# Slot placement of the second-layer sum pipeline (split of x2 and the diagonal tile, summing matmul, store into S) on the Tensor, Scalar and Vector engines

A Trainium2 kernel in raw Bass, reviewed for correctness before it was run.

## The reference

~~~python
import numpy as np
import jax
import jax.numpy as jnp
def _softmax(x, axis=-1):
    return jax.nn.softmax(x, axis=axis)
def _gelu(x):
    return jax.nn.gelu(x, approximate=True)
def _silu(x):
    return jax.nn.silu(x)
def _sigmoid(x):
    return jax.nn.sigmoid(x)
def _layernorm(x, axis=-1, eps=1e-05):
    m = jnp.mean(x, axis=axis, keepdims=True)
    v = jnp.var(x, axis=axis, keepdims=True)
    return (x - m) / jnp.sqrt(v + eps)
def _scatter_add(tgt, idx, src, axis=0):
    return tgt.at[idx].add(src)
def _segment_sum(src, seg, n):
    return jax.ops.segment_sum(src, seg, n)
kernel_name = 'mk_rec_standalone_d1_rec_r8_0b0195'
def setup_inputs(seed: int=0):
    np.random.seed(seed)
    _w = jnp.asarray
    def _rec_inputs():
        import jax
        import jax.numpy as jnp
        _rk = jax.random.key(seed)
        r_inputs = -0.000849101 + 1.0004 * jax.random.normal(jax.random.fold_in(_rk, 1), (512, 39, 16), jnp.float32)
        return r_inputs
    r_inputs = _rec_inputs()
    def _L0_rec_setup():
        import jax, jax.numpy as jnp
        import numpy as np
        B, F0, D = (256, 39, 16)
        CROSS = [128, 128, 128]
        key = jax.random.key(seed)
        k0, k1, k2, k3 = jax.random.split(key, 4)
        inputs = jax.random.normal(k0, (B, F0, D), dtype=jnp.float32)
        f0 = jax.random.normal(k1, (F0 * F0, CROSS[0]), dtype=jnp.float32) * 0.05
        f1 = jax.random.normal(k2, (CROSS[0] * F0, CROSS[1]), dtype=jnp.float32) * 0.05
        f2 = jax.random.normal(k3, (CROSS[1] * F0, CROSS[2]), dtype=jnp.float32) * 0.05
        return {'inputs': inputs, 'f0': f0, 'f1': f1, 'f2': f2}
    _L0_rec_all = _L0_rec_setup()
    _L0_rec_in = {k: v for k, v in _L0_rec_all.items() if k in ('f0', 'f1', 'f2')}
    del _L0_rec_all
    return {'r_inputs': r_inputs, 'L0_rec_f0': _L0_rec_in['f0'], 'L0_rec_f1': _L0_rec_in['f1'], 'L0_rec_f2': _L0_rec_in['f2']}
def reference(r_inputs, L0_rec_f0, L0_rec_f1, L0_rec_f2):
    import jax
    import jax.numpy as jnp
    def _L0_rec_ref(inputs, f0, f1, f2):
        import jax, jax.numpy as jnp
        import numpy as np
        B, F0, D = (256, 39, 16)
        CROSS = [128, 128, 128]
        filters = [f0, f1, f2]
        x0 = inputs
        xk = inputs
        outs = []
        for W in filters:
            b, f, d = x0.shape
            g = xk.shape[1]
            z = jnp.einsum('bfd,bgd->bfgd', x0, xk).reshape(b, f * g, d)
            cur = jnp.einsum('bpd,pm->bmd', z, W)
            outs.append(cur)
            xk = cur
        result = jnp.concatenate(outs, axis=1)
        return jnp.sum(result, axis=-1)
    y = _L0_rec_ref(r_inputs, L0_rec_f0, L0_rec_f1, L0_rec_f2)
    return y
_drawn_inputs = setup_inputs
def setup_inputs(seed=0):
    import zlib
    import numpy as np
    out = dict(_drawn_inputs(seed))
    spreads = {}
    factors = {}
    for name, (base, spread) in spreads.items():
        noise = np.random.default_rng([zlib.crc32(name.encode()), seed]).standard_normal(out[name].shape)
        drawn = base * np.exp(spread * noise) if base else spread * noise
        out[name] = jnp.asarray(drawn.astype(out[name].dtype))
    for name, factor in factors.items():
        out[name] = (out[name] * factor).astype(out[name].dtype)
    return out
~~~

## The kernel before

This version passed the check below.

~~~python
from contextlib import ExitStack
import concourse.bass as bass
from concourse import mybir
ALU = mybir.AluOpType
ACT = mybir.ActivationFunctionType
F32 = mybir.dt.float32
F32R = mybir.dt.float32r
AX_X = mybir.AxisListType.X
B, F, D, M = 512, 39, 16, 128
N = B * D
P = 128
CHUNK = 512
CHUNKS = N // CHUNK
TILE = 128
TPC = CHUNK // TILE
BT = TILE // D
BC = CHUNK // D
SHIFTS = F // 2 + 1
SPT = P // F
ROWS = SPT * F
PT = -(-SHIFTS // SPT)
F1 = F + 1
GF = 4
FV = 16
VG = [(f, GF) for f in range(0, FV, GF)]
SG = [(f, min(GF, F - f)) for f in range(FV, F, GF)]
NV, NS = len(VG), len(SG)
NG = NV + NS
IS_V = [0, 1, 0, 1, 0, 1, 0, 1, 0, 0]
GROUPS = []
for v in IS_V:
    GROUPS.append((v, sum(1 for k, _ in GROUPS if k == v)))
V_BANK = [0, 1, 2, 0, 1, 2, 0, 1]
S_BANK = [0, 1, 2, 0, 1, 2] * 2
RING = 3
ZR = 2
Z_AFTER = [0, 1, 2, 4, 5, 6, 8]
ZH_AFTER = [1, 3, 4, 7, 9, 10, 13]
ZL_AFTER = [1, 2, 4, 5, 6, 8, 9]
L1_AFTER = [4, 5, 6, 8, 9, 10, 12]
SUM_AFTER = 7
STORE_AFTER = 4
X1_AT = 5
X1H_AFTER = (TPC - 1) * NS + 1
STEPS = 6
PROD_FREE = [None, 1, 3, 2, 5, 4]
X1L_AFTER = (TPC - 1) * NV + 1
def rows_of(t):
    return F * min(SPT, SHIFTS - SPT * t)
def uses_back(places, i):
    return next(k for k in range(1, len(places) + 1) if places[(i - k) % len(places)] == places[i])
def cin(nc, xrows, xcols, xdiag, w0, w1, w2, yt):
    with ExitStack() as ctx:
        def sb(name, shape, dt=F32):
            return ctx.enter_context(nc.sbuf_tensor(name, shape, dt))
        def ps(name):
            return ctx.enter_context(nc.psum_tensor(name, [P, 512], F32))
        def sem(name):
            return ctx.enter_context(nc.semaphore(name))
        w1h = sb("w1h", [P, F * M], F32R)
        w1l = sb("w1l", [P, F * M], F32R)
        w2s = sb("w2s", [P, F * M])
        S = sb("S", [P, F1, B])
        early = S[:, :, :].rearrange("p f b -> p (f b)")
        w1raw = early[:, 0:F * M]
        w0pair = [early[0:ROWS, F * M + i * PT * M:F * M + (i + 1) * PT * M] for i in range(2)]
        w0sym = early[0:ROWS, F * M + 2 * PT * M:F * M + 3 * PT * M]
        w0h = sb("w0h", [ROWS, PT * M], F32R)
        w0l = sb("w0l", [ROWS, PT * M], F32R)
        xshift = [sb(f"xshift{t}", [ROWS, CHUNK]) for t in range(PT)]
        xbase = [sb(f"xbase{i}", [ROWS, CHUNK]) for i in range(2)]
        zh = [sb(f"zh{i}", [ROWS, CHUNK], F32R) for i in range(ZR)]
        zl = [sb(f"zl{i}", [ROWS, CHUNK], F32R) for i in range(ZR)]
        x1h = [sb(f"x1h{i}", [P, CHUNK], F32R) for i in range(2)]
        x1l = [sb(f"x1l{i}", [P, CHUNK], F32R) for i in range(2)]
        xcol = [sb(f"xcol{i}", [P, TPC * F]) for i in range(2)]
        xd = [sb(f"xd{i}", [P, BT * F1]) for i in range(2)]
        acc = [sb(f"acc{i}", [P, 2 * M]) for i in range(2)]
        acc_sum = sb("acc_sum", [P, M])
        prod0 = [sb(f"prod0{i}", [P, GF * M]) for i in range(2)]
        prod_rest = sb("prod_rest", [P, NS - 1, GF * M])
        q = [sb(f"q{i}", [P, M]) for i in range(2)]
        x2 = sb("x2", [P, M])
        x2h, x2l = sb("x2h", [P, M], F32R), sb("x2l", [P, M], F32R)
        xdh, xdl = sb("xdh", [P, BT * F1], F32R), sb("xdl", [P, BT * F1], F32R)
        y1 = sb("y1", [P, B])
        y3 = prod0[0][:, :]
        vbank = [ps(f"vbank{i}") for i in range(RING)]
        sbank = [ps(f"sbank{i}") for i in range(RING)]
        l1bank = ps("l1bank")
        Sbank = ps("Sbank")
        w0_loaded = sem("w0_loaded")
        w1_loaded = [sem(f"w1_loaded{i}") for i in range(NG)]
        w2_loaded = sem("w2_loaded")
        xshift_loaded = [sem(f"xshift_loaded{t}") for t in range(PT)]
        xbase_loaded = [sem(f"xbase_loaded{i}") for i in range(2)]
        xcol_loaded = [sem(f"xcol_loaded{i}") for i in range(2)]
        xd_loaded = [sem(f"xd_loaded{i}") for i in range(2)]
        w0sym_ready = sem("w0sym_ready")
        w0h_ready = sem("w0h_ready")
        w0l_ready = sem("w0l_ready")
        w1h_ready = sem("w1h_ready")
        w1l_ready = sem("w1l_ready")
        z_ready = sem("z_ready")
        zh_ready = sem("zh_ready")
        zl_ready = sem("zl_ready")
        l1_steps = sem("l1_steps")
        x1h_ready = sem("x1h_ready")
        x1l_ready = sem("x1l_ready")
        l1_free = sem("l1_free")
        v_full = sem("v_full")
        v_step = sem("v_step")
        sum_ready = sem("sum_ready")
        s_full = sem("s_full")
        s_done = sem("s_done")
        pool_step = sem("pool_step")
        q_ready = sem("q_ready")
        x2_ready = sem("x2_ready")
        dhead_ready = sem("dhead_ready")
        drest_ready = sem("drest_ready")
        S_full = sem("S_full")
        S_stored = sem("S_stored")
        y3_full = sem("y3_full")
        y3_ready = sem("y3_ready")
        y_stored = sem("y_stored")
        pieces = [VG[g] if v else SG[g] for v, g in GROUPS]
        def prod(j, g):
            return prod0[j % 2][:, :] if g == 0 else prod_rest[:, g - 1, :]
        def count(ck, per_chunk, more):
            return ck[0] * per_chunk + (ck[1] * per_chunk + more)
        def window(t, at):
            return bass.AP(xrows.tensor, at, [[N, rows_of(t) // F], [N, F], [1, CHUNK]])
        block = ctx.enter_context(nc.Block())
        @block.sync
        def _(sp):
            def at_column(ck, more):
                col = count(ck, CHUNK, more)
                return col if isinstance(col, int) else sp.snap(col)
            def load_shift(t, at):
                sp.dma_start(xshift[t][0:rows_of(t), :], window(t, at)).then_inc(xshift_loaded[t], 16)
            def load_base(par, ck):
                src = bass.AP(xrows.tensor, at_column(ck, 0), [[0, SPT], [N, F], [1, CHUNK]])
                sp.dma_start(xbase[par][:, :], src).then_inc(xbase_loaded[par], 16)
            def load_cols(par, ck):
                sp.dma_start(xcol[par][:, :], xcols[:, bass.ds(count(ck, TPC * F, 0), TPC * F)]) \
                  .then_inc(xcol_loaded[par], 16)
            def load_diag(par, tile):
                sp.dma_start(xd[par][:, :], xdiag[:, bass.ds(tile, BT * F1)]).then_inc(xd_loaded[par], 16)
            load_base(0, (0, 0))
            sp.dma_start(w0pair[0], w0[0, :, :]).then_inc(w0_loaded, 16)
            for t in range(2, PT, 2):
                load_shift(t, t * SPT * N)
            for i, (f, n) in enumerate(pieces):
                if i == NG // 2:
                    load_cols(0, (0, 0))
                if i % 2 == 0:
                    sp.dma_start(w1raw[:, f * M:(f + n) * M], w1[:, f * M:(f + n) * M]).then_inc(w1_loaded[i], 16)
            load_base(1, (1, 0))
            for t in range(PT):
                sp.wait_ge(l1_steps, t + 1)
                load_shift(t, t * SPT * N + CHUNK)
            load_cols(1, (1, 0))
            load_diag(0, 0)
            load_diag(1, BT * F1)
            sp.dma_start(w2s[:, :], w2[:, :]).then_inc(w2_loaded, 16)
            def chunk(ck, par, first=False, last=False, tail=False):
                if not first and not last:
                    sp.wait_ge(x2_ready, count(ck, TPC, 0))
                    load_cols(1 - par, (ck[0], ck[1] + 1))
                for j in range(TPC):
                    if not last and not tail:
                        if j == 0:
                            load_base(par, (ck[0], ck[1] + 2))
                        for t in range(PT):
                            if ZL_AFTER[t] // NV == j:
                                at = at_column((ck[0], ck[1] + 2), t * SPT * N)
                                sp.wait_ge(zl_ready, count(ck, PT, t + 1))
                                load_shift(t, at)
                    if not (first and j < 2):
                        sp.wait_ge(drest_ready, count(ck, TPC, j - 1))
                        load_diag(j % 2, count(ck, TPC * BT * F1, j * BT * F1))
            chunk((0, 0), 0, first=True)
            with sp.Fori(1, CHUNKS - 4, 2) as c:
                chunk((c, 0), 1)
                chunk((c, 1), 0)
            chunk((CHUNKS - 3, 0), 1)
            chunk((CHUNKS - 2, 0), 0, tail=True)
            chunk((CHUNKS - 1, 0), 1, last=True)
            sp.wait_ge(l1_free, CHUNKS)
            sp.dma_start(yt[0:M, :], y1[:, :]).then_inc(y_stored, 16)
            sp.wait_ge(S_stored, CHUNKS * TPC)
            sp.dma_start(yt[M:2 * M, :], S[:, F, :]).then_inc(y_stored, 16)
            sp.wait_ge(y3_ready, 1)
            sp.dma_start(yt[2 * M:3 * M, :], y3).then_inc(y_stored, 16)
            sp.wait_ge(y_stored, 3 * 16)
        @block.tensor
        def _(pe):
            def layer1_plain(t):
                r = rows_of(t)
                pe.wait_ge(z_ready, t + 1)
                pe.matmul(l1bank[:, :], w0sym[0:r, t * M:(t + 1) * M], xshift[t][0:r, :],
                          start=(t == 0), stop=(t == PT - 1)).then_inc(l1_steps, 1)
            def layer1(t, ck):
                r = rows_of(t)
                wc = slice(t * M, (t + 1) * M)
                pe.wait_ge(zl_ready, count(ck, PT, t + 1 - PT))
                h, l = zh[t % ZR][0:r, :], zl[t % ZR][0:r, :]
                pe.matmul(l1bank[:, :], w0h[0:r, wc], h, start=(t == 0), stop=False)
                pe.matmul(l1bank[:, :], w0h[0:r, wc], l, start=False, stop=False)
                pe.matmul(l1bank[:, :], w0l[0:r, wc], h, start=False, stop=(t == PT - 1)).then_inc(l1_steps, 1)
            def scores(ck, par, j, i, first):
                v, g = GROUPS[i]
                if v:
                    per, bank, places, full, (f, n) = NV, vbank, V_BANK, v_full, VG[g]
                else:
                    per, bank, places, full, (f, n) = NS, sbank, S_BANK, s_full, SG[g]
                g2 = per * (j % 2) + g
                back = uses_back(places, g2)
                if not (first and per * j + g < back):
                    past = per * j + g - back + 1
                    if v:
                        pe.wait_ge(v_step, count(ck, FV * TPC, GF * past))
                    else:
                        pe.wait_ge(s_done, count(ck, NS * TPC, past))
                out = bank[places[g2]][:, 0:n * M]
                cols = slice(j * TILE, (j + 1) * TILE)
                wc = slice(f * M, (f + n) * M)
                if first and j == 0:
                    pe.wait_ge(w1l_ready, i + 1)
                if i % 2 == 0:
                    pe.matmul(out, x1h[par][:, cols], w1h[:, wc], start=True, stop=False)
                    pe.matmul(out, x1h[par][:, cols], w1l[:, wc], start=False, stop=False)
                    if j == 0 and i == 0:
                        pe.wait_ge(x1l_ready, count(ck, 1, 1))
                    pe.matmul(out, x1l[par][:, cols], w1h[:, wc], start=False, stop=True).then_inc(full, 1)
                else:
                    pe.matmul(out, x1l[par][:, cols], w1h[:, wc], start=True, stop=False)
                    pe.matmul(out, x1h[par][:, cols], w1h[:, wc], start=False, stop=False)
                    pe.matmul(out, x1h[par][:, cols], w1l[:, wc], start=False, stop=True).then_inc(full, 1)
            def sum_d(ck, j, only=False):
                pe.wait_ge(drest_ready, count(ck, TPC, j + 1))
                if not only:
                    pe.wait_ge(S_stored, count(ck, TPC, j))
                out = Sbank[:, 0:BT * F1]
                pe.matmul(out, x2h[:, :], xdh[:, :], start=True, stop=False)
                pe.matmul(out, x2h[:, :], xdl[:, :], start=False, stop=False)
                pe.matmul(out, x2l[:, :], xdh[:, :], start=False, stop=True).then_inc(S_full, 1)
            def layer3(b0, b1, between=None):
                for f in range(F):
                    if between and f in between:
                        sum_d((CHUNKS - 1, 0), between[f])
                    mm = pe.matmul(l1bank[:, b0:b1], w2s[:, f * M:(f + 1) * M], S[:, f, b0:b1],
                                   start=(f == 0), stop=(f == F - 1))
                mm.then_inc(y3_full, 1)
            def chunk(ck, par, first=False, last=False):
                pe.wait_ge(x1h_ready, count(ck, 1, 1))
                for j in range(TPC):
                    for i, (v, g) in enumerate(GROUPS):
                        scores(ck, par, j, i, first)
                        if i == SUM_AFTER and not (first and j < 2):
                            sum_d(ck, j - 2, only=first and j == 2)
                        for t in range(PT):
                            if not last and v and L1_AFTER[t] == NV * j + g:
                                if t == 0 and first:
                                    pe.wait_ge(w0l_ready, 1)
                                if t == 0:
                                    pe.wait_ge(l1_free, count(ck, 1, 1))
                                layer1(t, (ck[0], ck[1] + 1))
            pe.wait_ge(w0sym_ready, 1)
            for t in range(PT):
                layer1_plain(t)
            chunk((0, 0), 0, first=True)
            with pe.Fori(1, CHUNKS - 2, 2) as c:
                chunk((c, 0), 1)
                chunk((c, 1), 0)
            chunk((CHUNKS - 1, 0), 1, last=True)
            pe.wait_ge(w2_loaded, 16)
            pe.wait_ge(S_stored, CHUNKS * TPC // 2)
            layer3(0, B // 2, between={F // 2: TPC - 2, F - F // 4: TPC - 1})
            pe.wait_ge(S_stored, CHUNKS * TPC)
            layer3(B // 2, B)
        @block.scalar
        def _(act):
            def split_x1(ck, par):
                act.wait_ge(l1_steps, count(ck, PT, PT))
                act.activation(x1h[par][:, :], l1bank[:, :], ACT.Copy).then_inc(x1h_ready, 1)
            def store_S(ck, j):
                act.wait_ge(S_full, count(ck, TPC, j + 1))
                act.activation(S[:, :, bass.ds(count(ck, BC, j * BT), BT)],
                               Sbank[:, 0:BT * F1].rearrange("p (b f) -> p f b", f=F1), ACT.Copy).then_inc(S_stored, 1)
            def heads(t, ck):
                r = rows_of(t)
                act.wait_ge(z_ready, count(ck, PT, t + 1))
                act.wait_ge(l1_steps, count(ck, PT, max(t - ZR + 1, 0)))
                act.activation(zh[t % ZR][0:r, :], xshift[t][0:r, :], ACT.Copy).then_inc(zh_ready, 1)
            def sum_heads(ck, j, only=False):
                act.wait_ge(xd_loaded[j % 2], count(ck, 16 * TPC // 2, 16 * (j // 2 + 1)))
                if not only:
                    act.wait_ge(S_full, count(ck, TPC, j))
                act.activation(xdh[:, :], xd[j % 2][:, :], ACT.Copy)
                act.wait_ge(x2_ready, count(ck, TPC, j + 1))
                act.activation(x2h[:, :], x2[:, :], ACT.Copy).then_inc(dhead_ready, 1)
            def chunk(ck, par, first=False, last=False):
                act.wait_ge(xcol_loaded[par], count(ck, 8, 8 if par else 16))
                for j in range(TPC):
                    for g, (f0, n) in enumerate(SG):
                        if g == 1 and not (first and j < 2):
                            act.wait_ge(q_ready, count(ck, TPC, j - 1))
                        if g > 0 and not (first and j < 1):
                            act.wait_ge(pool_step, count(ck, TPC * STEPS, (j - 1) * STEPS + PROD_FREE[g]))
                        act.wait_ge(s_full, count(ck, NS * TPC, NS * j + g + 1))
                        for i in range(n):
                            op = act.activation(prod(j, g)[:, i * M:(i + 1) * M],
                                                sbank[S_BANK[NS * (j % 2) + g]][:, i * M:(i + 1) * M], ACT.Copy,
                                                scale=xcol[par][:, j * F + f0 + i:j * F + f0 + i + 1])
                        op.then_inc(s_done, 1)
                        if g == STORE_AFTER and not (first and j < 2):
                            store_S(ck, j - 2)
                        if g == 5 and not (first and j == 0):
                            sum_heads(ck, j - 1, only=first and j == 1)
                        for t in range(PT):
                            if not last and ZH_AFTER[t] == NS * j + g:
                                heads(t, (ck[0], ck[1] + 1))
                        if not last and X1H_AFTER == NS * j + g:
                            split_x1((ck[0], ck[1] + 1), 1 - par)
            for t in (0, *range(1, PT, 2)):
                act.dma_start(xshift[t][0:rows_of(t), :], window(t, t * SPT * N)).then_inc(xshift_loaded[t], 16)
                if t == 0:
                    act.dma_start(w0pair[1], w0[1, :, :]).then_inc(w0_loaded, 16)
            for i, (f, n) in enumerate(pieces):
                if i % 2 == 1:
                    act.dma_start(w1raw[:, f * M:(f + n) * M], w1[:, f * M:(f + n) * M]).then_inc(w1_loaded[i], 16)
            for i, (f, n) in enumerate(pieces):
                act.wait_ge(w1_loaded[i], 16)
                act.activation(w1h[:, f * M:(f + n) * M], w1raw[:, f * M:(f + n) * M], ACT.Copy).then_inc(w1h_ready, 1)
                if i == X1_AT:
                    split_x1((0, 0), 0)
            act.wait_ge(w0sym_ready, 1)
            act.activation(w0h[:, :], w0sym, ACT.Copy).then_inc(w0h_ready, 1)
            chunk((0, 0), 0, first=True)
            with act.Fori(1, CHUNKS - 2, 2) as c:
                chunk((c, 0), 1)
                chunk((c, 1), 0)
            chunk((CHUNKS - 1, 0), 1, last=True)
            store_S((CHUNKS - 1, 0), TPC - 2)
            sum_heads((CHUNKS - 1, 0), TPC - 1)
            store_S((CHUNKS - 1, 0), TPC - 1)
            act.wait_ge(y3_full, 2)
            act.activation(y3, l1bank[:, :], ACT.Copy).then_inc(y3_ready, 1)
        @block.vector
        def _(dve):
            def products(t, ck, par):
                r = rows_of(t)
                if t == 0:
                    dve.wait_ge(xbase_loaded[par], count(ck, 8, 8 if par else 16))
                dve.wait_ge(xshift_loaded[t], count(ck, 16, 16))
                dve.tensor_tensor(xshift[t][0:r, :], xbase[par][0:r, :], xshift[t][0:r, :], ALU.mult).then_inc(z_ready, 1)
            def rests(t, ck):
                r = rows_of(t)
                dve.wait_ge(zh_ready, count(ck, PT, t + 1 - PT))
                dve.tensor_tensor(zl[t % ZR][0:r, :], xshift[t][0:r, :], zh[t % ZR][0:r, :].bitcast(F32), ALU.subtract) \
                   .then_inc(zl_ready, 1)
            def split_x1(ck, par):
                dve.wait_ge(x1h_ready, count(ck, 1, 1))
                dve.tensor_tensor(x1l[par][:, :], l1bank[:, :], x1h[par][:, :].bitcast(F32), ALU.subtract) \
                   .then_inc(x1l_ready, 1)
                dve.tensor_reduce(y1[:, bass.ds(count(ck, BC, 0), BC)],
                                  l1bank[:, :].rearrange("p (b d) -> p b d", d=D), AX_X, ALU.add).then_inc(l1_free, 1)
            def fold(ck, j):
                a = acc[j % 2]
                dve.wait_ge(v_step, count(ck, FV * TPC, FV * (j + 1)))
                dve.tensor_tensor(acc_sum[:, :], a[:, 0:M], a[:, M:2 * M], ALU.add).then_inc(sum_ready, 1)
            def finish_x2(ck, j):
                dve.wait_ge(sum_ready, count(ck, TPC, j + 1))
                dve.wait_ge(q_ready, count(ck, TPC, j + 1))
                dve.tensor_tensor(x2[:, :], acc_sum[:, :], q[j % 2][:, :], ALU.add).then_inc(x2_ready, 1)
            def sum_rests(ck, j):
                dve.wait_ge(dhead_ready, count(ck, TPC, j + 1))
                dve.tensor_tensor(xdl[:, :], xd[j % 2][:, :], xdh[:, :].bitcast(F32), ALU.subtract)
                dve.tensor_tensor(x2l[:, :], x2[:, :], x2h[:, :].bitcast(F32), ALU.subtract).then_inc(drest_ready, 1)
            def scale_and_sum(ck, par, j, g):
                f0, n = VG[g]
                bank = vbank[V_BANK[NV * (j % 2) + g]]
                dve.wait_ge(v_full, count(ck, NV * TPC, NV * j + g + 1))
                for i in range(n):
                    f = f0 + i
                    a = acc[j % 2][:, f % 2 * M:(f % 2 + 1) * M]
                    x = xcol[par][:, j * F + f:j * F + f + 1]
                    src = bank[:, i * M:(i + 1) * M]
                    if f < 2:
                        dve.tensor_scalar(a, src, x, None, ALU.mult).then_inc(v_step, 1)
                    else:
                        dve.wait_ge(v_step, count(ck, FV * TPC, FV * j + f - 1))
                        dve.scalar_tensor_tensor(a, src, x, a, ALU.mult, ALU.add).then_inc(v_step, 1)
            def chunk(ck, par, first=False, last=False):
                dve.wait_ge(xcol_loaded[par], count(ck, 8, 8 if par else 16))
                for j in range(TPC):
                    for g in range(NV):
                        scale_and_sum(ck, par, j, g)
                        if g == 1 and not (first and j < 2):
                            sum_rests(ck, j - 2)
                        if not (first and j == 0):
                            if g == 0:
                                fold(ck, j - 1)
                            if g == 2:
                                finish_x2(ck, j - 1)
                        for t in range(PT):
                            if not last and ZL_AFTER[t] == NV * j + g:
                                rests(t, (ck[0], ck[1] + 1))
                            if not last and Z_AFTER[t] == NV * j + g:
                                products(t, (ck[0], ck[1] + 1), 1 - par)
                        if not last and X1L_AFTER == NV * j + g:
                            split_x1((ck[0], ck[1] + 1), 1 - par)
            for t in range(PT):
                products(t, (0, 0), 0)
                if t == 0:
                    dve.wait_ge(w0_loaded, 32)
                    dve.tensor_tensor(w0sym, w0pair[0], w0pair[1], ALU.add).then_inc(w0sym_ready, 1)
            for i, (f, n) in enumerate(pieces):
                wc = slice(f * M, (f + n) * M)
                dve.wait_ge(w1h_ready, i + 1)
                dve.tensor_tensor(w1l[:, wc], w1raw[:, wc], w1h[:, wc].bitcast(F32), ALU.subtract).then_inc(w1l_ready, 1)
                if i == X1_AT:
                    split_x1((0, 0), 0)
            dve.wait_ge(w0h_ready, 1)
            dve.tensor_tensor(w0l[:, :], w0sym, w0h[:, :].bitcast(F32), ALU.subtract).then_inc(w0l_ready, 1)
            chunk((0, 0), 0, first=True)
            with dve.Fori(1, CHUNKS - 2, 2) as c:
                chunk((c, 0), 1)
                chunk((c, 1), 0)
            chunk((CHUNKS - 1, 0), 1, last=True)
            sum_rests((CHUNKS - 1, 0), TPC - 2)
            fold((CHUNKS - 1, 0), TPC - 1)
            finish_x2((CHUNKS - 1, 0), TPC - 1)
            sum_rests((CHUNKS - 1, 0), TPC - 1)
        @block.gpsimd
        def _(pool):
            def sum_products(ck, j, early=False):
                n = SG[-1][1] * M
                p = [prod(j, g) for g in range(NS)]
                H = GF * M // 2
                def wait_groups(k):
                    pool.wait_ge(s_done, count(ck, NS * TPC, NS * j + k))
                def add(out, a, b, after=None):
                    if after:
                        pool.wait_ge(pool_step, count(ck, TPC * STEPS, STEPS * j + after))
                    return pool.tensor_tensor(out, a, b, ALU.add)
                wait_groups(2)
                add(p[0], p[0], p[1]).then_inc(pool_step, 1)
                wait_groups(4)
                add(p[2], p[2], p[3]).then_inc(pool_step, 1)
                add(p[0], p[0], p[2], after=2).then_inc(pool_step, 1)
                wait_groups(6)
                add(p[4][:, 0:n], p[4][:, 0:n], p[5][:, 0:n]).then_inc(pool_step, 1)
                add(p[0], p[0], p[4], after=4).then_inc(pool_step, 1)
                add(p[0][:, 0:H], p[0][:, 0:H], p[0][:, H:2 * H], after=5).then_inc(pool_step, 1)
                if not early:
                    pool.wait_ge(x2_ready, count(ck, TPC, j - 1))
                pool.wait_ge(pool_step, count(ck, TPC * STEPS, STEPS * j + 6))
                add(q[j % 2][:, :], p[0][:, 0:M], p[0][:, M:2 * M]).then_inc(q_ready, 1)
            for j in range(TPC):
                sum_products((0, 0), j, early=j < 2)
            with pool.Fori(1, CHUNKS) as c:
                for j in range(TPC):
                    sum_products((c, 0), j)
_INS = ["xrows", "xcols", "xdiag", "w0", "w1", "w2"]
def kernel(r_inputs, L0_rec_f0, L0_rec_f1, L0_rec_f2):
    import numpy as np
    import concourse.bacc as bacc
    from concourse import mybir as mb
    from concourse.bass_utils import run_bass_kernel_spmd
    x = np.asarray(r_inputs)
    f0 = np.asarray(L0_rec_f0).reshape(F, F, M)
    rows = x.transpose(1, 0, 2).reshape(F, N)
    xrows = np.concatenate([rows, rows[:SHIFTS]], axis=0)
    tiles = x.transpose(0, 2, 1).reshape(N // TILE, TILE, F)
    xcols = tiles.transpose(1, 0, 2).reshape(TILE, -1)
    diag = np.zeros((TILE, N // TILE, BT, F1), x.dtype)
    for b in range(BT):
        diag[b * D:(b + 1) * D, :, b, :F] = tiles[:, b * D:(b + 1) * D, :].transpose(1, 0, 2)
        diag[b * D:(b + 1) * D, :, b, F] = 1
    w0 = np.zeros((2, PT * SPT, F, M), f0.dtype)
    fs = np.arange(F)
    for s in range(SHIFTS):
        w0[0, s] = f0[fs, (fs + s) % F]
        if s:
            w0[1, s] = f0[(fs + s) % F, fs]
    w0 = w0.reshape(2, PT, ROWS, M).transpose(0, 2, 1, 3).reshape(2, ROWS, PT * M)
    w1, w2 = (np.asarray(w).reshape(F, M, M).transpose(1, 0, 2).reshape(M, F * M) for w in (L0_rec_f1, L0_rec_f2))
    arrays = {n: np.ascontiguousarray(a) for n, a in zip(_INS, (xrows, xcols, diag.reshape(TILE, -1), w0, w1, w2))}
    nc = bacc.Bacc("TRN2", target_bir_lowering=False, num_devices=1)
    args = [nc.dram_tensor(n, a.shape, mb.dt.from_np(a.dtype), kind="ExternalInput").ap() for n, a in arrays.items()]
    yt = nc.dram_tensor("yt", (3 * M, B), mb.dt.float32, kind="ExternalOutput").ap()
    cin(nc, *args, yt)
    r = run_bass_kernel_spmd(nc, [arrays], core_ids=[0])
    return np.ascontiguousarray(r.results[0]["yt"].T)
~~~

## The change

The kernel computes three cross layers, and sums layer 2 over d with a small three-pass float32r matmul against a diagonal tile. The change moves the stages of that sum to other slots of the per-tile schedule. The heads of x2 and the diagonal are made one group earlier on the Scalar engine. The rests, the summing matmul and the copy into S each come one group later, and the Scalar engine's wait on `q_ready` also moves one group later, so that engines should spend less time waiting on each other.

~~~diff
--- before.py
+++ after.py
@@ -37,10 +37,10 @@
 Z_AFTER = [0, 1, 2, 4, 5, 6, 8]
 ZH_AFTER = [1, 3, 4, 7, 9, 10, 13]
 ZL_AFTER = [1, 2, 4, 5, 6, 8, 9]
 L1_AFTER = [4, 5, 6, 8, 9, 10, 12]
-SUM_AFTER = 7
-STORE_AFTER = 4
+SUM_AFTER = 8
+STORE_AFTER = 5
 X1_AT = 5
 X1H_AFTER = (TPC - 1) * NS + 1
 STEPS = 6
 PROD_FREE = [None, 1, 3, 2, 5, 4]
@@ -303,9 +303,9 @@
             def chunk(ck, par, first=False, last=False):
                 act.wait_ge(xcol_loaded[par], count(ck, 8, 8 if par else 16))
                 for j in range(TPC):
                     for g, (f0, n) in enumerate(SG):
-                        if g == 1 and not (first and j < 2):
+                        if g == 2 and not (first and j < 2):
                             act.wait_ge(q_ready, count(ck, TPC, j - 1))
                         if g > 0 and not (first and j < 1):
                             act.wait_ge(pool_step, count(ck, TPC * STEPS, (j - 1) * STEPS + PROD_FREE[g]))
                         act.wait_ge(s_full, count(ck, NS * TPC, NS * j + g + 1))
@@ -315,9 +315,9 @@
                                                 scale=xcol[par][:, j * F + f0 + i:j * F + f0 + i + 1])
                         op.then_inc(s_done, 1)
                         if g == STORE_AFTER and not (first and j < 2):
                             store_S(ck, j - 2)
-                        if g == 5 and not (first and j == 0):
+                        if g == 4 and not (first and j == 0):
                             sum_heads(ck, j - 1, only=first and j == 1)
                         for t in range(PT):
                             if not last and ZH_AFTER[t] == NS * j + g:
                                 heads(t, (ck[0], ck[1] + 1))
@@ -396,9 +396,9 @@
                 dve.wait_ge(xcol_loaded[par], count(ck, 8, 8 if par else 16))
                 for j in range(TPC):
                     for g in range(NV):
                         scale_and_sum(ck, par, j, g)
-                        if g == 1 and not (first and j < 2):
+                        if g == 2 and not (first and j < 2):
                             sum_rests(ck, j - 2)
                         if not (first and j == 0):
                             if g == 0:
                                 fold(ck, j - 1)
~~~

## The check

The check is the build for the chip, then a run in the instruction-level simulator with its race detector on. The run must end, and the outputs must be finite and agree with the reference within bounds. The ways it can end:

A. it passes
B. a data race: two accesses to the same memory (SBUF, PSUM or DRAM) that nothing orders, a PSUM bank conflict among them
C. a semaphore race: a wait that different increments can meet, or an increment or clear that is not ordered with a wait and can change what the wait sees
D. deadlock or hang: instructions wait on each other for ever, whether the build finds the cycle, the simulator stops, or the run times out
E. NaN or inf turns up in an output or on the way
F. wrong values: finite, but they differ from the reference by more than the check allows
G. a read of memory that was never written or still holds another tile's data, or an access out of bounds
H. the build refuses the kernel: no space, an operand or instruction that the hardware rules do not allow, or a check of the builder such as low-precision accumulation
I. the chip stops the program with an error

## The review, before the run

Notation: tile j, chunk offset dropped. There are four V groups and six S groups per tile. Group index 8 on the Tensor engine is S group 4.

**New order inside tile j.** The Vector engine runs `sum_rests(j-2)` after V group 2, directly before `finish_x2(j-1)`. The Tensor engine runs `sum_d(j-2)` after S group 4. The Scalar engine runs `sum_heads(j-1)` after S group 4 and `store_S(j-2)` after S group 5.

**xdh, x2h.** `sum_heads(j-1)` overwrites them after `S_full >= j-1`, so `sum_d(j-2)` has read them. That matmul waited for `drest_ready >= j-1`, so the Vector reads are over too. Safe.

**xdl, x2l.** `sum_rests(j-2)` waits for `dhead_ready >= j-1`. `sum_heads(j-2)` had waited for `S_full >= j-2`, so `sum_d(j-3)` is finished. Safe.

**Sbank.** `sum_d(j-2)` waits for `S_stored >= j-2`, which `store_S(j-3)` gives in tile j-1. `store_S(j-2)` waits for `S_full >= j-1`. Swapping it with `sum_heads` breaks neither. Safe.

**prod0.** The moved `q_ready` wait does not protect the group 0 write, since it stood after that write before as well. The protection is `sum_heads(j-2)` in tile j-1: `x2_ready >= j-1` implies `q_ready >= j-1`, so Pool has finished with the buffer of that parity. It still precedes tile j. The other product slots keep their `pool_step` waits. Safe.

**xd.** `load_diag` for tile j waits for `drest_ready >= j-1`, so both readers of tile j-2 are done. The load for tile j-1 follows V group 2 of tile j-1 and is needed at S group 4 of tile j. Safe.

**Deadlock.**
- Scalar at S group 4 now needs `x2_ready >= j` before `heads(2)` (tile 0) and `heads(5)` (tile 1). `finish_x2(j-1)` stands before `rests(1)` and `rests(4)` in V group 2. Neither of those needs the delayed heads.
- `heads(2)` needs `layer1(0)` in tile 1. The Tensor engine reaches it through `sum_d` of tile 0, S group 5 and tile 1's first groups. Their banks need only S groups 2 and 3 and V group 1 of tile 0.
- `heads(5)` needs `layer1(3)` in tile 2, hence `rests(3)` at V group 1 of tile 1 and `heads(3)` at S group 1. No cycle.
- First chunk: `sum_heads(0, only=True)` needs `finish_x2(0)` in tile 1. Reached.
- Tail: `sum_d(2)` needs `store_S(1)` from S group 5 of tile 3, and `sum_rests(2)`. Reached.

**Counts.** Each stage still runs once per tile, with `first` skipping the same tiles, so every total is unchanged. Each compute counter has one incrementing engine.

**x2, the place of least trust.** `sum_rests(j-2)` ends with a read of `x2`, and `finish_x2(j-1)` writes `x2` as the next Vector instruction. Its waits are `sum_ready >= j`, from the fold at V group 0, and `q_ready >= j`, from Pool. Neither implies that `sum_rests(j-2)` has completed.

Before, V group 2 lay between them. At f=10 it waits for f=8's `v_step`, issued after the rests, which proved the read complete. That proof is gone, and only the order of one queue remains.

The Scalar read of `x2` is covered by `dhead_ready`. The remaining hazard is write-after-read on one in-order engine. The Trainium skill's VectorE page measures stale data for same-engine read-after-write and describes the next op as starting only once the pipe has emptied. A write by the later instruction should therefore not overtake the earlier read. A detector that demands a completion semaphore for every same-engine pair would still report it. The old code has no unguarded pair of this kind outside the Tensor engine to settle the matter.

**Numerics and build.** Operands, shapes and dtypes are unchanged, as is the order of the additions.

Chances: A 0.53, B 0.39, C 0.01, D 0.04, E 0.005, F 0.01, G 0.005, H 0.005, I 0.005.

Forecast: A.

## The result

The version failed with a data race.

~~~text
RaceCondition: Single-core race (core 0)
WRITE(x2) without proper synchronization with prior op READ(x2) which is DVE instruction #84, but this WRITE is only synchronized with DVE instructions through #80.
Prior Instruction I-2664 : DVE TensorTensor out=[dt.float32r@x2l_set:[[128, 128], [1, 128]]] in=[dt.float32@x2_set:[[128, 128], [1, 128]], dt.float32@x2h_set:[[128, 128], [1, 128]]] op=AluOpType.subtract  update:S[drest_ready]++1
Current Instruction I-2667 : DVE TensorTensor wait:S[q_ready]>=2 out=[dt.float32@x2_set:[[128, 128], [1, 128]]] in=[dt.float32@acc_sum_set:[[128, 128], [1, 128]], dt.float32@q1_set:[[128, 128], [1, 128]]] op=AluOpType.add  update:S[x2_ready]++1
~~~

## Why

**The fault.** In the Vector engine's `chunk`, the change moved `sum_rests(ck, j - 2)` from `if g == 1` to `if g == 2`. `finish_x2(ck, j - 1)` already ran at `if g == 2`, so the two calls are now back to back. `sum_rests` ends with the subtraction that reads `x2` into `x2l`. `finish_x2` then overwrites `x2`.

`finish_x2` has two waits. `dve.wait_ge(sum_ready, count(ck, TPC, j + 1))` covers the fold issued after V group 0. `dve.wait_ge(q_ready, count(ck, TPC, j + 1))` covers Pool's work. Neither shows that the `x2l` subtraction has completed. That subtraction increments `drest_ready`, and no wait in the Vector engine's code names that semaphore.

**Which trip.** The message has `S[q_ready]>=2` and `q1_set`. So it is `finish_x2` for tile 1, issued in tile 2 of chunk 0. That is the first tile in which `not (first and j < 2)` lets `sum_rests` run.

**The two numbers in the message.** The Vector instructions can be counted, leaving waits out:

- Setup: 7 products and `w0sym` (8), 10 `w1l` pieces and the 2 of `split_x1` (20), `w0l` (21).
- Tile 0: 16 scale steps, 3 products, 2 rests (42).
- Tile 1: 16 scale steps, fold, finish, 3 products, 3 rests (66).
- Tile 2, group 0: 4 scale steps, fold, one rest, one product (73).
- Tile 2, group 1: 4 scale steps, one rest (78).
- Tile 2, group 2: f=8 to f=11 are #79 to #82. `sum_rests` is #83 and #84. `finish_x2` is #85.

So #84 is the read of `x2`. The last Vector wait that reaches furthest belongs to f=11: `dve.wait_ge(v_step, count(ck, FV * TPC, FV * j + f - 1))`. It asks for f=0 to f=9 of this tile, and f=9 is #80. This is the message's "only synchronized with DVE instructions through #80".

**Why the version before passed.** There `sum_rests` followed group 1, so the `x2` read was #79 and f=8 to f=11 were #81 to #84. The wait of f=11 then covered everything through f=9, which was #82. The `v_step` waits of group 2 ordered the pair as a side effect. No line was written for that pair.

The same two calls stay adjacent in every later tile, so the gap recurs there. The tail is not affected: its `fold` comes after `sum_rests`, and `finish_x2` waits for that fold through `sum_ready`.

**Repair (not run).** The smallest is to restore `if g == 1 and not (first and j < 2):` in front of `sum_rests`. The group 2 scale steps then stand between read and write again, as in the version that passed. To keep the later slot instead, `finish_x2(ck, j)` needs a wait for `drest_ready` to reach `count(ck, TPC, j)`, left out for tile 0 of chunk 0. The Vector engine has issued that increment just before, so the wait cannot close a cycle. Either one gives the checker a real completion order and does not merely hide the pair.

The moves of `SUM_AFTER`, `STORE_AFTER`, the Scalar wait on `q_ready` and `sum_heads` neither give nor take away an order between these two instructions.

**Not settled.** The run reports this race only. Whether the other four moved placements would finish cleanly is not shown.

## On a chip

Nothing shown establishes harm on a chip. The Trainium skill's page "VectorE: DVE Perf Modes" measures stale data for a same-engine read after a write with no semaphore between, whereas this pair is a write after a read. That a later instruction in the same in-order queue cannot overwrite bytes the earlier one has yet to read is plausible but not measured there.

## The review in hindsight

The review named the cause exactly and chose another letter. It found that `sum_rests` and `finish_x2` are adjacent, that neither wait implies the read completed, and that group 2's `v_step` waits used to prove it.

The step that went wrong is: "A write by the later instruction should therefore not overtake the earlier read." That is an argument about silicon, used to forecast a check that runs a race detector. It also leaned on the skill page's account of the pipe emptying. The same page calls that gap "**not** a data-visibility fence" and adds "A next op that is not held starts earlier".

The review also wrote: "The old code has no unguarded pair of this kind outside the Tensor engine to settle the matter." That absence should have counted against the forecast. On the Vector engine and Pool the code places waits between dependent instructions of one engine: `v_step` between accumulation steps, `sum_ready` between `fold` and `finish_x2`, and `after=` on Pool's adds. A new pair without one was the exception.

The remaining checks of buffers, cycles and counts were not contradicted by the run.

## What to carry to other kernels

When a stage moves to another slot, list for each buffer it reads the next writer on the same engine, and find the semaphore wait that shows the read completed. Such an order may rest on waits of unrelated instructions that happened to stand in between, and it goes when the two become neighbours. The race detector here did not accept program order on the Vector engine for a write after a read. Count the engine's instructions to the last one that a wait covers, and check that the earlier access is not beyond it.
